# Reordering of the per-batch schedule and of the Gram-block evacuation (G, Gl, D) across the Vector and Scalar engines

A Trainium2 kernel in raw Bass, reviewed for correctness before it was run.

## The reference

~~~python
import numpy as np
import jax
import jax.numpy as jnp
def _softmax(x, axis=-1):
    return jax.nn.softmax(x, axis=axis)
def _gelu(x):
    return jax.nn.gelu(x, approximate=True)
def _silu(x):
    return jax.nn.silu(x)
def _sigmoid(x):
    return jax.nn.sigmoid(x)
def _layernorm(x, axis=-1, eps=1e-05):
    m = jnp.mean(x, axis=axis, keepdims=True)
    v = jnp.var(x, axis=axis, keepdims=True)
    return (x - m) / jnp.sqrt(v + eps)
def _scatter_add(tgt, idx, src, axis=0):
    return tgt.at[idx].add(src)
def _segment_sum(src, seg, n):
    return jax.ops.segment_sum(src, seg, n)
kernel_name = 'mk_xattn_seq_d1_seqx_r4_088bf2'
def setup_inputs(seed: int=0):
    np.random.seed(seed)
    _w = jnp.asarray
    def _rec_inputs():
        import jax
        import jax.numpy as jnp
        _rk = jax.random.key(seed)
        x = -0.000719 + 1.001 * jax.random.normal(jax.random.fold_in(_rk, 1), (8, 112, 320), jnp.float32)
        _lenS = 112 - jax.random.randint(jax.random.fold_in(_rk, 7), (8,), 0, max(1, 112 // 4) + 1, jnp.int32)
        _lenS2 = 375 - jax.random.randint(jax.random.fold_in(_rk, 8), (8,), 0, max(1, 375 // 4) + 1, jnp.int32)
        _ctx_2048P = jax.random.normal(jax.random.fold_in(_rk, 11), (8, 16, 512), jnp.float32)
        _ctx_2048c = jax.random.dirichlet(jax.random.fold_in(_rk, 511), 0.3 * jnp.ones((16,), jnp.float32), (8, 375))
        _ctx_2048t = jnp.einsum('bsk,bkd->bsd', _ctx_2048c, _ctx_2048P)
        _ctx_2048t = _ctx_2048t * jax.lax.rsqrt(jnp.mean(jnp.square(_ctx_2048t)) + 1e-12) * 0.953939
        ctx_2048 = 0.00257118 + 0.99863 * (_ctx_2048t + 0.3 * jax.random.normal(jax.random.fold_in(_rk, 611), (8, 375, 512), jnp.float32))
        fside_S_0 = jax.random.uniform(jax.random.fold_in(_rk, 12), (112,), jnp.float32, 0.0, 0.999706)
        return (x, ctx_2048, fside_S_0)
    x, ctx_2048, fside_S_0 = _rec_inputs()
    def _L0_xattn_setup():
        import jax, jax.numpy as jnp
        import numpy as np
        HEADS = 20
        NUM_TOKENS = 4
        IP_SCALE = 1.0
        SEM_SCALE = 0.5
        RESCALE = 1.0
        EPS = 1e-12
        def _l2norm(x, axis=-1):
            n = jnp.sqrt(jnp.sum(x * x, axis=axis, keepdims=True))
            return x / jnp.maximum(n, EPS)
        key = jax.random.key(seed)
        ks = jax.random.split(key, 10)
        B, S, C = (2, 256, 320)
        T, E = (81, 512)
        inp = {'hidden_states': jax.random.normal(ks[0], (B, S, C), jnp.float32), 'encoder_hidden_states': jax.random.normal(ks[1], (B, T, E), jnp.float32), 'spatial_mask': jax.random.uniform(ks[2], (S,), jnp.float32), 'W_q': jax.random.normal(ks[3], (C, C), jnp.float32) * C ** (-0.5), 'W_k': jax.random.normal(ks[4], (E, C), jnp.float32) * E ** (-0.5), 'W_v': jax.random.normal(ks[5], (E, C), jnp.float32) * E ** (-0.5), 'W_k_ip': jax.random.normal(ks[6], (E, C), jnp.float32) * E ** (-0.5), 'W_v_ip': jax.random.normal(ks[7], (E, C), jnp.float32) * E ** (-0.5), 'W_out': jax.random.normal(ks[8], (C, C), jnp.float32) * C ** (-0.5), 'b_out': jnp.zeros((C,), jnp.float32)}
        return inp
    _L0_xattn_all = _L0_xattn_setup()
    _L0_xattn_in = {k: v for k, v in _L0_xattn_all.items() if k in ('W_q', 'W_k', 'W_v', 'W_k_ip', 'W_v_ip', 'W_out', 'b_out')}
    del _L0_xattn_all
    return {'x': x, 'ctx_2048': ctx_2048, 'fside_S_0': fside_S_0, 'L0_xattn_W_q': _L0_xattn_in['W_q'], 'L0_xattn_W_k': _L0_xattn_in['W_k'], 'L0_xattn_W_v': _L0_xattn_in['W_v'], 'L0_xattn_W_k_ip': _L0_xattn_in['W_k_ip'], 'L0_xattn_W_v_ip': _L0_xattn_in['W_v_ip'], 'L0_xattn_W_out': _L0_xattn_in['W_out'], 'L0_xattn_b_out': _L0_xattn_in['b_out']}
def reference(x, ctx_2048, fside_S_0, L0_xattn_W_q, L0_xattn_W_k, L0_xattn_W_v, L0_xattn_W_k_ip, L0_xattn_W_v_ip, L0_xattn_W_out, L0_xattn_b_out):
    import jax
    import jax.numpy as jnp
    def _L0_xattn_ref(hidden_states, encoder_hidden_states, spatial_mask, W_q, W_k, W_v, W_k_ip, W_v_ip, W_out, b_out):
        import jax, jax.numpy as jnp
        import numpy as np
        HEADS = 20
        NUM_TOKENS = 4
        IP_SCALE = 1.0
        SEM_SCALE = 0.5
        RESCALE = 1.0
        EPS = 1e-12
        def _l2norm(x, axis=-1):
            n = jnp.sqrt(jnp.sum(x * x, axis=axis, keepdims=True))
            return x / jnp.maximum(n, EPS)
        B, S, C = hidden_states.shape
        H = HEADS
        Dh = C // H
        attn_scale = Dh ** (-0.5)
        residual = hidden_states
        text_ehs = encoder_hidden_states[:, :-NUM_TOKENS]
        ip_ehs = encoder_hidden_states[:, -NUM_TOKENS:]
        def heads(x):
            return x.reshape(B, -1, H, Dh).transpose(0, 2, 1, 3)
        q = heads(hidden_states @ W_q)
        k_t = heads(text_ehs @ W_k)
        v_t = heads(text_ehs @ W_v)
        scores_t = jnp.einsum('bhsd,bhtd->bhst', q, k_t) * attn_scale
        probs_t = jax.nn.softmax(scores_t, axis=-1)
        text_out = jnp.einsum('bhst,bhtd->bhsd', probs_t, v_t)
        text_out = text_out.transpose(0, 2, 1, 3).reshape(B, S, C)
        k_ip = heads(ip_ehs @ W_k_ip)
        v_ip = heads(ip_ehs @ W_v_ip)
        attn_scores = jnp.einsum('bhsd,bhnd->bhsn', q, k_ip) * attn_scale
        qsem = jnp.einsum('bhst,bte->bhse', probs_t, text_ehs)
        qsem = _l2norm(qsem)
        ip_n = _l2norm(ip_ehs)
        sem = jnp.einsum('bhse,bne->bhsn', qsem, ip_n)
        sem = jax.lax.stop_gradient(sem)
        fused = attn_scores + SEM_SCALE * sem
        probs_ip = jax.nn.softmax(fused, axis=-1)
        probs_ip = probs_ip * spatial_mask[None, None, :, None]
        ip_out = jnp.einsum('bhsn,bhnd->bhsd', probs_ip, v_ip)
        ip_out = ip_out.transpose(0, 2, 1, 3).reshape(B, S, C)
        out = text_out + IP_SCALE * ip_out
        out = out @ W_out + b_out
        out = out + residual
        return out / RESCALE
    x = _L0_xattn_ref(x, ctx_2048, fside_S_0, L0_xattn_W_q, L0_xattn_W_k, L0_xattn_W_v, L0_xattn_W_k_ip, L0_xattn_W_v_ip, L0_xattn_W_out, L0_xattn_b_out)
    return x
_drawn_inputs = setup_inputs
def setup_inputs(seed=0):
    import zlib
    import numpy as np
    out = dict(_drawn_inputs(seed))
    spreads = {'L0_xattn_b_out': (0.0, 0.1)}
    factors = {}
    for name, (base, spread) in spreads.items():
        noise = np.random.default_rng([zlib.crc32(name.encode()), seed]).standard_normal(out[name].shape)
        drawn = base * np.exp(spread * noise) if base else spread * noise
        out[name] = jnp.asarray(drawn.astype(out[name].dtype))
    for name, factor in factors.items():
        out[name] = (out[name] * factor).astype(out[name].dtype)
    return out
~~~

## The kernel before

This version passed the check below.

Parts that the change does not touch are left out, as marked.

~~~python
import numpy as np
import concourse.bass as bass
from concourse import mybir
from contextlib import ExitStack
B, S, C, E = 8, 112, 320, 512
NTOK, NIP = 375, 4
T = NTOK - NIP
H, D = 20, 16
NG = 5
TP = 384
KW = T + 1
KH = KW // 2
KT = 2 * TP
IP0 = KW
EPS = 1e-12
NP = NTOK + 1
MV = 22
ROWS = (128, 128, T - 256)
CW = (128, 128, 64)
GOFF = (0, 384, 640)
LOFF = (0, 256)
TINY = 1e-30
STACK = ((0, 3), (1, 2), (2, 1))
FILLS = 19
FIRST, REST = 1, 6
HH = 10
K0 = (len(STACK) + 6) * 16
WARM = 15
KQ = (len(STACK) + 6) * 16
def kq(b):
    return KQ * (b // 3) + (16 * len(STACK) if b % 3 == 0 else KQ + 16)
def spread(core, *others):
    keyed = []
    for w, units in enumerate((core,) + others):
        keyed += [((k + 0.5) / len(units), w, u) for k, u in enumerate(units)]
    return [u for _, _, u in sorted(keyed, key=lambda t: (t[0], t[1]))]
def flat(units):
    return [v for u in units for v in (u if isinstance(u, list) else [u])]
ROUNDS = ("S0 K0 m m g m S1 m v S2 m K1 m G0",
          "S0 g m S1 m v D0 S2 K2 m G1 m",
          "S0 g m S1 T0 T1 v r0 m D1 S2 m G2 pw m V0",
          "Kr S0 r1 g m D2 S1 m V1 m m v r2 m S2 m mT z V2",
          "p E g pT v cT S0 S1 o S2")
EARLY = ("m S0 m K1 g m S1 m S2 m",
         "S0 m g m S1 K2 m S2 v D0 m m",
         "S0 m g m S1 m v D1 S2 V0 m m",
         "Kr S0 m g m D2 V1 m S1 m m v S2 mT V2",
         "E g v S0 S1 S2")
LATE = "p g pT v S0 cT S1 S2 o"
LAST = ("S0 g2 S1 g1 g0 S2 v T0 T1",
        "S0 r0 pw g2 S1 g1 g0 S2 v",
        "S0 r1 g2 S1 g1 r2 g0 S2 v",
        "S0 z g2 p S1 g1 g0 S2 v pT T0'",
        "g2 cT r0' pw' g1 o g0 r1' v vW r2' z' p'")
def master_schedule():
    def split(b):
        return [("E", b, 0), ("El", b, 0), ("E", b, 1), ("El", b, 1)]
    qs = [[("q", c, n) for c in range(3)] for n in range(2)]
    order = [("w", 0)] + split(0) + qs[0]
    order += [("K", 0, c) for c in range(3)] + [("Kr", 0), ("w", 1)] + qs[1] + [("kip", c) for c in range(3)] + [("vip",)] + split(1)
    order += [u for c in range(3) for u in (("G", 0, c), ("K", 1, c))] + [("Kr", 1)]
    side = [u for c in range(3) for u in (("V", 0, c), ("D", 0, c))] + [("qip", b) for b in range(B)]
    side = spread(side, [("max", 0, h) for h in range(H)])
    cut = side.index(("qip", 3))
    order += side[:cut] + split(2) + side[cut:]
    order += [("mT", 0)] + [("G", 1, i) for i in range(3)] + [("St", 0, 0), ("St", 0, 1), ("K", 2, 0), ("St", 0, 2)]
    for b in range(B):
        n, f = b + 1, b - 1
        maxes = iter([("max", n, h) for h in range(H)])
        for r, words in enumerate(LAST if n == B else ROUNDS if b else EARLY):
            g = NG * b + r
            unit = {"S0": ("St", g + 1, 0), "S1": ("St", g + 1, 1), "S2": ("St", g + 1, 2)} if g + 1 < NG * B else {}
            if g:
                unit.update({"v": ("pv", g - 1)})
            if n < B:
                unit.update({"V0": ("V", n, 0), "V1": ("V", n, 1), "V2": ("V", n, 2), "mT": ("mT", n)})
            if b and n < B:
                unit.update({"G0": ("G", n, 0), "G1": ("G", n, 1), "G2": ("G", n, 2)})
            if n < B:
                unit.update({"D0": ("D", n, 0), "D1": ("D", n, 1), "D2": ("D", n, 2)})
            if n + 1 < B:
                unit.update({"K0": ("K", n + 1, 0), "K1": ("K", n + 1, 1), "K2": ("K", n + 1, 2), "Kr": ("Kr", n + 1)})
            if b:
                unit.update({"T0": ("T", f, 0), "T1": ("T", f, 1), "pw": ("pw", f, 0), "r0": ("r", f, 0, 0), "r1": ("r", f, 0, 1),
                             "r2": ("r", f, 0, 2), "z": ("z", f, 0), "p": ("p", f, 0), "pT": ("pT", f), "cT": ("cT", f),
                             "o": ("o", f)})
            if n == B:
                unit.update({"vW": ("vW", b)})
                unit.update({"T0'": ("T", b, 0), "pw'": ("pw", b, 0), "r0'": ("r", b, 0, 0), "r1'": ("r", b, 0, 1),
                             "r2'": ("r", b, 0, 2), "z'": ("z", b, 0), "p'": ("p", b, 0)})
            if b in (B - 3, B - 2) and r == NG - 1:
                words = LATE
            for w in words.split():
                if w == "g":
                    order += [("gram", g, j) for j in (2, 1, 0)]
                elif w in ("g2", "g1", "g0"):
                    order.append(("gram", g, int(w[1])))
                elif w == "m":
                    order += [u for u in [next(maxes, None)] if u and n < B]
                elif w == "E":
                    order += split(b + 3) if b + 3 < B else []
                elif w in unit:
                    order.append(unit[w])
    b = B - 1
    order += [("pv", NG * B - 1), ("T", b, 1), ("cT0", b), ("vWo", b, 0), ("end", 0), ("pw", b, 1)]
    order += [("cT", b), ("ot", b, 0), ("vWo", b, 1), ("ot", b, 1), ("end", 1), ("z", b, 1), ("end", 2)]
    order += [("pT", b), ("o", b)]
    return order
def behind(order):
    out, held = [], []
    for u in order:
        if u[0] == "K" and u[1] >= 2:
            out, held = out + held, [u]
        elif u[0] == "G":
            out, held = out + held + [u], [("Gl",) + u[1:]]
        else:
            out.append(u)
            if u[0] in ("max", "gram", "mT", "o", "K"):
                out, held = out + held, []
    return out + held
def late_g(order):
    out, held = [], []
    for u in order:
        if u[0] == "G" and u[1] >= 2:
            held.append(u)
        else:
            out.append(u)
            if u[0] == "St":
                out, held = out + held, []
    return out + held
RING = ("K", "G", "D", "V", "T", "pT", "cT", "o", "max", "mT")
NR = 3
PRO = ("q", "kip", "vip", "qip")
def heads(b, i):
    return slice(0, H) if b < B - 1 else (slice(0, 12), slice(12, H))[i]
def build(nc, xT, xr, ctxT, ctxip, mask, wq, wk, wv, wkip, wvip, wout, bout, ident_d, hm_q, hm_v, krow, out):
    f32, bf16 = mybir.dt.float32, mybir.dt.bfloat16
    ALU = mybir.AluOpType
    ACT = mybir.ActivationFunctionType
    AX = mybir.AxisListType
    order = master_schedule()
    seq = {u: n for n, u in enumerate([u for u in order if u[0] in RING])}
    posp = {u: n for n, u in enumerate([u for u in order if u[0] in PRO])}
    kd = nc.dram_tensor("kd", [2, 3, C, TP], bf16, kind="Internal").ap()
    qd = nc.dram_tensor("qd", [2, 3, 4, C, S], bf16, kind="Internal").ap()
    vd = nc.dram_tensor("vd", [B, NIP, C], f32, kind="Internal").ap()
    ctx = ExitStack()
    with ctx:
        def sb(name, shape, dt=f32):
            return ctx.enter_context(nc.sbuf_tensor(name, shape, dt))
        def sem(name):
            return ctx.enter_context(nc.semaphore(name))
        f32r = mybir.dt.float32r
        qst = [sb(f"qst{i}", [99, H, S], bf16) for i in range(3)]
        kst = [sb(f"kst{i}", [(99, 128, 128)[i], H, TP], bf16) for i in range(3)]
        et = sb("et", [128, 4, NP])
        eh = [sb(f"eh{i}", [128, 4, NP], f32r) for i in range(2)]
# ... lines 158 to 163 left out
        wo_s = sb("wo_s", [128, 3, C])
        Gh = [sb(f"Gh{i}", [128, 768], f32r) for i in range(2)]
        Gl = [sb(f"Gl{i}", [128, 384], f32r) for i in range(2)]
        gc = [sb(f"gc{i}", [128, 3]) for i in range(2)]
        grc = [sb(f"grc{i}", [128, 3]) for i in range(2)]
        dj = [sb(f"dj{i}", [128, 128]) for i in range(3)]
        Vt = [sb(f"Vt{i}", [128, 3, H, MV]) for i in range(2)]
# ... lines 171 to 175 left out
        ET_IP = sb("ET_IP", [128, 4, B * NIP])
# ... lines 177 to 191 left out
        OT = [sb(f"OT{i}", [128, NG, S]) for i in range(2)]
        R = sb("R", [S, H, 32])
# ... lines 194 to 224 left out
        P = [ctx.enter_context(nc.psum_tensor(f"P{i}", [128, 512], f32)) for i in range(2)]
        Y = [ctx.enter_context(nc.psum_tensor(f"Y{i}", [128, 512], f32)) for i in range(2)]
        O = ctx.enter_context(nc.psum_tensor("O", [128, 512], f32))
        PR = [ctx.enter_context(nc.psum_tensor(f"PR{i}", [128, 512], f32)) for i in range(NR)]
# ... lines 229 to 259 left out
        s_ring = sem("s_ring")
        s_free = [sem(f"s_free{i}") for i in range(NR)]
        s_kh = sem("s_kh")
        s_kres = sem("s_kres")
# ... lines 264 to 303 left out
        def transposed(b, n):
            cut = 3 if b == B - 1 else 4
            return (0, cut) if n == 0 else (cut, NG)
        def filled(eng, u):
            eng.wait_ge(s_ring, seq[u] + 1)
        def freed(eng, n):
            eng.wait_ge(s_free[n % NR], n // NR + 1)
        block = ctx.enter_context(nc.Block())
        def written(b):
# ... lines 313 to 317 left out
        def _(sp):
# ... lines 319 to 358 left out
            for u in order:
# ... lines 360 to 384 left out
                elif u[0] == "K" and u[2] == 2:
# ... lines 386 to 388 left out
                    if b >= 2:
                        sp.wait_ge(s_kr[(b - 2) % 3], kq(b - 2))
                        if b == 2:
                            sp.wait_ge(s_k0, K0)
                    for c in range(2):
                        sp.dma_start(kd[b % 2, :, 128 * c:128 * c + 128, :].rearrange("j p t -> p j t"),
# ... lines 395 to 450 left out
        def _(pool):
# ... lines 452 to 483 left out
            for u in order:
# ... lines 485 to 487 left out
                if u[0] == "K" and u[2] == 2 and u[1]:
# ... lines 489 to 493 left out
                    for j in range(2):
                        r, n = kr[:, 0:KT + KH], KT + KH
                        if j == 0:
                            pool.tensor_scalar(ks[:, 1, 0:n], r, 1.0, 0.0, ALU.mult, ALU.add).then_inc(s_km, 1)
                        else:
                            pool.tensor_tensor(ks[:, 2, 0:n], r, ks[:, 1, 0:n], ALU.subtract).then_inc(s_ksp, 1)
                        if j == 0:
                            pool.wait_ge(s_km, b)
                if u[0] == "gram" and u[2] < 2 and u[1] < NG * B - 1:
                    g, j = u[1], u[2]
                    total = pa[g % 2]
# ... lines 505 to 508 left out
                if u[0] == "El" and u[1] >= 2:
                    b, sl = u[1], slice(2 * u[2], 2 * u[2] + 2)
                    pool.wait_ge(s_eh, 2 * b + u[2] + 1)
                    filled(pool, ("V", b - 2, 2))
                    pool.tensor_tensor(el[b % 2][:, sl, :], et[:, sl, :], eh[b % 2][:, sl, :].bitcast(f32),
                                       ALU.subtract).then_inc(s_el, 1)
                if u[0] == "T":
                    b, i = u[1], u[2]
                    if b == 0 and i == 0:
                        pool.wait_ge(s_w2, 16 * REST)
                    if i == 0:
                        pool.wait_ge(s_vr[b % 2], 16 * (b // 2 + 1))
                        pool.tensor_tensor(vr[b % 2], vr[b % 2], hv[:, :], ALU.mult).then_inc(s_vb, 1)
                    if (b, i) != (B - 1, 1) and (i == 1 or b == B - 1):
                        hs = heads(b, i)
                        freed(pool, seq[u])
                        pool.tensor_tensor(t1[:, hs], R[:, hs, 20], R[:, hs, 20], ALU.mult).then_inc(s_sd, 1)
                if u[0] == "pw":
                    b, i = u[1], u[2]
                    hs = heads(b, i)
                    pool.wait_ge(s_clamp, b + i + 1)
                    power = pool.tensor_tensor(t1[:, hs], ssq[:, hs], halfm[:, hs], ALU.pow)
                    if (b, i) == (B - 1, 1):
                        power.then_inc(s_pw, 1)
                    else:
                        link(power)
                if u[0] in ("r", "p"):
# ... lines 536 to 540 left out
                    if u[0] == "p":
                        pool.wait_ge(s_zr, b + i + 1)
                        link(pool.tensor_scalar(zm[:, hs], zm[:, hs], mask_s[:, 0:1], 0.0, ALU.mult, ALU.add))
                        pool.tensor_tensor(pp, pp, zb, ALU.mult).then_inc(s_p, 1)
                    elif u[3] == 0:
                        pool.wait_ge(s_rd, b + i + 1)
                        if b:
                            filled(pool, ("cT", b - 1))
                        pool.tensor_tensor(tn[:, hs, :], R[:, hs, 0:D], rden[:, hs].unsqueeze(2).broadcast_to([S, w, D]),
                                           ALU.mult).then_inc(s_tn, 1)
                    elif u[3] == 1:
                        if b == 0:
                            pool.wait_ge(s_nip, 3)
                        link(pool.tensor_tensor(zz, R[:, hs, 16:20], t1[:, hs].unsqueeze(2).broadcast_to([S, w, NIP]), ALU.mult))
                        link(pool.tensor_tensor(zz, zz, nip[:, NIP * b:NIP * b + NIP].unsqueeze(1).broadcast_to([S, w, NIP]),
                                                ALU.mult))
                        pool.tensor_tensor(zz, zz, Sip[:, b, :].rearrange("p (h n) -> p h n", n=NIP)[:, hs, :],
                                           ALU.add).then_inc(s_zs, 1)
                    else:
                        pool.wait_ge(s_zx, b + i + 1)
                        pool.tensor_tensor(zz, zz, zb, ALU.subtract).then_inc(s_z, 1)
                if u[0] in ("cT", "vW") and u != ("cT", B - 1):
                    b = u[1]
                    pool.wait_ge(s_xr[b % 2], 16 * (b // 2 + 1))
# ... lines 565 to 570 left out
        def _(act):
# ... lines 572 to 574 left out
            for u in late_g(order):
                k = u[0]
                bank = PR[seq[u] % NR] if k in RING else None
                if u == ("w", 0):
                    act.wait_ge(s_wk, 16)
                    act.activation(wk2[:, :, :], wk_s[:, :, 256:C], ACT.Copy)
                    act.activation(wkh[:, :, :], wk_s[:, :, 0:256], ACT.Copy).then_inc(s_wh, 1)
                elif u == ("w", 1):
                    act.wait_ge(s_wr_, 16)
                    act.activation(wvh[:, :, :], wv_s, ACT.Copy).then_inc(s_wh, 1)
                elif k == "E":
                    b, sl = u[1], slice(2 * u[2], 2 * u[2] + 2)
                    act.wait_ge(s_et, 16 * (b + 1))
                    if b >= 2:
                        filled(act, ("V", b - 2, 2))
                    act.activation(eh[b % 2][:, sl, :], et[:, sl, :], ACT.Copy).then_inc(s_eh, 1)
                elif k in PRO:
                    act.wait_ge(s_pp, posp[u] + 1)
                    src = pro[posp[u] % 4]
                    if k == "q":
                        c, n = u[1], u[2]
                        act.activation(qT[0:CW[c], c, 448 * n:448 * n + 448], src[0:CW[c], 0:448], ACT.Copy,
                                       scale=D ** -0.5).then_inc(s_pa, 1)
                    elif k == "kip":
                        act.activation(kipT[0:CW[u[1]], u[1], :], src[0:CW[u[1]], 0:32], ACT.Copy).then_inc(s_pa, 1)
                    elif k == "vip":
                        act.activation(vip, src[0:32, 0:C], ACT.Copy).then_inc(s_pa, 1)
                    else:
                        act.activation(Sip[:, u[1], :], src[0:S, 0:80], ACT.Copy).then_inc(s_pa, 1)
                elif k == "K":
                    b, c, w = u[1], u[2], (KW, KW, KH)[u[2]]
                    filled(act, u)
                    if b:
                        act.wait_ge(s_kw, written(b))
                    act.activation(ks[:, 0, TP * c:TP * c + w], bank[:, 0:w], ACT.Copy).then_inc(s_kh, 1)
                elif k == "G":
                    b, i, r = u[1], u[2], ROWS[u[2]]
                    act.wait_ge(s_gd, 3 * b + i + 1)
                    if b == 0:
                        act.wait_ge(s_set, FILLS)
                    if b >= 2:
                        act.wait_ge(s_gram, 3 * NG * (b - 1))
                    rest = T - 128 * i - r
                    if rest:
                        act.activation(Gh[b % 2][0:r, GOFF[i] + r:GOFF[i] + r + rest], bank[0:r, r:r + rest],
                                       ACT.Copy, scale=grc[b % 2][0:r, i:i + 1])
                    if b >= 2:
                        act.wait_ge(s_pv, NG * (b - 1))
                    act.activation(Vt[b % 2][0:r, i, :, 16:20],
                                   bank[0:r, IP0 - 128 * i:NP - 128 * i].unsqueeze(1).broadcast_to([r, H, NIP]),
                                   ACT.Copy).then_inc(s_gh, 1)
                elif k == "V":
                    b, i, r = u[1], u[2], ROWS[u[2]]
                    filled(act, u)
                    if b >= 2:
                        act.wait_ge(s_pv, NG * (b - 1))
                    act.activation(Vt[b % 2][0:r, i, :, 0:D], bank[0:r, 0:C].rearrange("p (h d) -> p h d", d=D),
                                   ACT.Copy).then_inc(s_free[seq[u] % NR], 1)
                elif k == "St":
                    g, c = u[1], u[2]
                    act.wait_ge(s_st, 3 * g + c + 1)
                    if g >= 3:
                        act.wait_ge(s_pv, g - 2)
                    e = eb[g % 3][:, 448 * c:448 * c + 448]
                    act.activation(e, P[(3 * g + c) % 2][:, 0:448], ACT.Exp).then_inc(s_exp, 1)
                    act.wait_ge(s_exp, 3 * g + c + 1)
                    if g >= 2:
                        act.wait_ge(s_gram, 3 * (g - 1))
                    act.activation(er[g % 2][:, 448 * c:448 * c + 448], e, ACT.Copy,
                                   scale=gc[g // NG % 2][:, c:c + 1]).then_inc(s_er, 1)
                elif k == "pv":
# ... lines 646 to 648 left out
                    if b >= 2:
                        filled(act, ("T", b - 2, 1))
                    sl = (g % 4) * S
                    act.activation(OT[b % 2][:, r, :], O[:, sl:sl + S], ACT.Copy).then_inc(s_ot, 1)
                elif k == "T":
                    b, n = u[1], u[2]
                    filled(act, u)
                    if b:
                        act.wait_ge(s_p, b)
                    lo, hi = transposed(b, n)
                    act.activation(R[:, 4 * lo:4 * hi, :], bank[0:S, 0:128 * (hi - lo)].rearrange("p (h d) -> p h d", d=32),
                                   ACT.Copy).then_inc(s_free[seq[u] % NR], 1)
                elif k == "z":
                    hs = heads(u[1], u[2])
                    act.wait_ge(s_z, u[1] + u[2] + 1)
                    act.activation(pe_[:, hs, :], z[:, hs, :], ACT.Exp).then_inc(s_ze, 1)
                elif k == "vW":
                    act.wait_ge(s_vp, 1)
                    filled(act, ("K", u[1], 2))
                    act.wait_ge(s_el, 2 * B)
                    for c, w in enumerate(CW):
                        last = act.activation(vrT[0:w, c, :], P[1][0:w, 80 * c:80 * c + 80], ACT.Copy)
                    last.then_inc(s_va, 1)
                elif k == "vWo" and u[2] == 1:
                    act.wait_ge(s_vp, 2)
                    act.activation(vrWo, P[0][0:80, 0:C], ACT.Copy).then_inc(s_va, 1)
                elif k == "pT":
                    filled(act, u)
                    act.activation(pTs[:, :], bank[0:80, 0:S], ACT.Copy).then_inc(s_free[seq[u] % NR], 1)
                elif k == "cT0":
                    act.wait_ge(s_cp, 1)
                    act.activation(cTs[:, 0, :], Y[0][:, 0:S], ACT.Copy).then_inc(s_ca, 1)
                elif k == "cT" and u[1] == B - 1:
                    filled(act, u)
                    act.activation(cTs[:, 1, :], bank[:, S:2 * S], ACT.Copy)
                    act.activation(cTs[0:64, 2, :], bank[0:64, 2 * S:3 * S], ACT.Copy).then_inc(s_free[seq[u] % NR], 1)
                elif k == "cT":
                    filled(act, u)
                    act.activation(cTs[:, 0:2, :], bank[:, 0:2 * S].rearrange("p (c s) -> p c s", c=2), ACT.Copy)
                    act.activation(cTs[0:64, 2, :], bank[0:64, 2 * S:3 * S], ACT.Copy).then_inc(s_free[seq[u] % NR], 1)
        @block.vector
        def _(dve):
# ... lines 691 to 696 left out
            for u in behind(order):
                k = u[0]
                bank = PR[seq[u] % NR] if k in RING else None
                if k == "El" and u[1] < 2:
                    b, sl = u[1], slice(2 * u[2], 2 * u[2] + 2)
                    dve.wait_ge(s_eh, 2 * b + u[2] + 1)
                    dve.tensor_tensor(el[b % 2][:, sl, :], et[:, sl, :], eh[b % 2][:, sl, :].bitcast(f32),
                                      ALU.subtract).then_inc(s_el, 1)
                if u == ("w", 0):
                    dve.wait_ge(s_wh, 1)
                    dve.tensor_tensor(wkl[:, :, :], wk_s[:, :, 0:256], wkh[:, :, :].bitcast(f32), ALU.subtract).then_inc(s_wl, 1)
                if u == ("w", 1):
                    dve.wait_ge(s_wh, 2)
                    dve.tensor_tensor(wvl[:, :, :], wv_s, wvh[:, :, :].bitcast(f32), ALU.subtract).then_inc(s_wl, 1)
                if k == "q":
                    c, n, w = u[1], u[2], CW[u[1]]
# ... lines 713 to 717 left out
                    link(dve.tensor_copy(o[:, 0, :], q))
                    link(dve.tensor_tensor(r, q, o[:, 0, :], ALU.subtract))
                    link(dve.tensor_copy(o[:, 1, :], r))
                    dve.tensor_tensor(o[:, 2, :], r, o[:, 1, :], ALU.subtract).then_inc(s_spl, 1)
                elif u == ("V", 0, 0):
                    dve.wait_ge(s_wi, 16 * 4)
                    dve.tensor_tensor(sq[:, :, :], ET_IP[:, :, :], ET_IP[:, :, :], ALU.mult).then_inc(s_sq, 1)
                    for c, w in enumerate(CW):
                        dve.wait_ge(s_pa, posp[("kip", c)] + 1)
                        src = kipT[0:w, c, :].rearrange("p (b n) -> p b n", b=B).unsqueeze(2).broadcast_to([w, B, H, NIP])
                        m = hq[0:w, c, :].unsqueeze(1).unsqueeze(3).broadcast_to([w, B, H, NIP])
                        dve.tensor_tensor(kblk[0:w, c, :, :].rearrange("p b (h n) -> p b h n", n=NIP), src, m,
                                          ALU.mult).then_inc(s_kb, 1)
                elif k == "K":
                    b, c, w = u[1], u[2], (KW, KW, KH)[u[2]]
                    dve.wait_ge(s_kh, 3 * b + c + 1)
                    if c == 0 and b >= 2:
                        dve.wait_ge(s_ksp, b - 1)
                    dve.tensor_tensor(kr[:, TP * c:TP * c + w], bank[:, 0:w], ks[:, 0, TP * c:TP * c + w],
                                      ALU.subtract).then_inc(s_kres, 1)
                    dve.wait_ge(s_kres, 3 * b + c + 1)
                    dve.sem_inc(s_free[seq[u] % NR], 1)
                    if b == 0:
                        if c == 0:
                            dve.wait_ge(s_pad, 3)
                        sl = slice(TP * c, TP * c + (TP, TP, KH)[c])
                        link(dve.tensor_copy(ks[:, 1, sl], kr[:, sl]))
                        dve.tensor_tensor(ks[:, 2, sl], kr[:, sl], ks[:, 1, sl], ALU.subtract).then_inc(s_k0s, 1)
                elif k == "G":
                    b, i, r = u[1], u[2], ROWS[u[2]]
                    if b == 0:
                        dve.wait_ge(s_set, FILLS)
                        dve.wait_ge(s_mk, 16)
                    if b >= 2:
                        dve.wait_ge(s_gram, 3 * NG * (b - 1))
                    filled(dve, u)
                    c, rc = gc[b % 2][0:r, i:i + 1], grc[b % 2][0:r, i:i + 1]
                    low, diag = dj[i][0:r, 0:r], Gh[b % 2][0:r, GOFF[i]:GOFF[i] + r]
                    link(dve.scalar_tensor_tensor(low, bank[0:r, 0:r], 1.0, ident[0:r, 0:r], ALU.mult, ALU.mult, accum_out=c))
                    link(dve.tensor_scalar(c, c, TINY, None, ALU.max))
                    link(dve.reciprocal(rc, c))
                    link(dve.scalar_tensor_tensor(diag, bank[0:r, 0:r], rc, half_upper[0:r, 0:r], ALU.mult, ALU.mult))
                    dve.scalar_tensor_tensor(low, bank[0:r, 0:r], rc, diag.bitcast(f32), ALU.mult, ALU.subtract).then_inc(s_gd, 1)
                    dve.wait_ge(s_gd, 3 * b + i + 1)
                    dve.scalar_tensor_tensor(low, low, c, upper[0:r, 0:r], ALU.mult, ALU.mult).then_inc(s_ru, 1)
                elif k == "Gl":
                    b, i, r = u[1], u[2], ROWS[u[2]]
                    n = seq[("G", b, i)]
                    o, rest = GOFF[i], T - 128 * i - r
                    dve.wait_ge(s_gh, 3 * b + i + 1)
                    if rest:
                        dve.scalar_tensor_tensor(Gl[b % 2][0:r, LOFF[i]:LOFF[i] + rest], PR[n % NR][0:r, r:r + rest],
                                                 grc[b % 2][0:r, i:i + 1], Gh[b % 2][0:r, o + r:o + r + rest].bitcast(f32),
                                                 ALU.mult, ALU.subtract).then_inc(s_free[n % NR], 1)
                    else:
                        dve.sem_inc(s_free[n % NR], 1)
                elif k == "D":
                    b, i, r = u[1], u[2], ROWS[u[2]]
                    filled(dve, u)
                    diag = Gh[b % 2][0:r, GOFF[i]:GOFF[i] + r]
                    dve.scalar_tensor_tensor(diag, bank[0:r, 0:r], grc[b % 2][0:r, i:i + 1], diag.bitcast(f32), ALU.mult,
                                             ALU.add).then_inc(s_free[seq[u] % NR], 1)
                elif k == "max":
                    b, h = u[1], u[2]
                    filled(dve, u)
                    dve.tensor_reduce(mx[b % 2][:, h:h + 1], bank[0:S, 0:T], AX.X, ALU.max).then_inc(s_free[seq[u] % NR], 1)
                elif k == "mT":
                    b = u[1]
                    filled(dve, u)
                    if b:
                        dve.wait_ge(s_mr[(b - 1) % 2], 48 * ((b - 1) // 2 + 1))
                    p = bank[0:H, 0:S]
                    link(dve.tensor_scalar(ma[:, 0, :], p, -1.0, None, ALU.mult))
                    dve.scalar_tensor_tensor(mr[:, :], p, -1.0, ma[:, 0, :], ALU.mult, ALU.subtract).then_inc(s_free[seq[u] % NR], 1)
                    freed(dve, seq[u])
                    link(dve.tensor_copy(ma[:, 1, :], mr[:, :]))
                    dve.tensor_tensor(ma[:, 2, :], mr[:, :], ma[:, 1, :], ALU.subtract).then_inc(s_ms, 1)
                elif k == "gram":
                    g, j = u[1], u[2]
                    y = 3 * g + 2 - j
                    dve.wait_ge(s_gram, y + 1)
                    if y == 0:
                        dve.wait_ge(s_pa, len(posp))
                    if j == 2 and g >= 2:
                        dve.wait_ge(s_pv, g - 1)
                    if j < 2 and g:
                        dve.wait_ge(s_S, 2 * g - j)
                    dve.tensor_tensor((pz, pm, pa[g % 2])[j], eb[g % 3][:, 448 * j:448 * j + 448], Y[y % 2][:, 0:448],
                                      ALU.mult).then_inc(s_P, 1)
                elif k == "T" and u == ("T", 0, 1):
                    dve.wait_ge(s_nq, 3)
# ... lines 809 to 811 left out
                    dve.wait_ge(s_nip, 2)
                    dve.tensor_scalar(nip[:, :], nip[:, :], 0.5, None, ALU.mult).then_inc(s_nip, 1)
                elif k == "end":
                    b, hs = B - 1, heads(B - 1, 1)
                    w = hs.stop - hs.start
                    zz, zb = z[:, hs, :], zm[:, hs].unsqueeze(2).broadcast_to([S, w, NIP])
                    if u[1] == 0:
                        freed(dve, seq[("T", b, 1)])
                        link(dve.tensor_tensor(t1[:, hs], R[:, hs, 20], R[:, hs, 20], ALU.mult))
                        dve.scalar_tensor_tensor(ssq[:, hs], t1[:, hs], EPS * EPS, R[:, hs, 21], ALU.mult, ALU.max).then_inc(s_clamp, 1)
                        link(dve.reciprocal(rden[:, hs], R[:, hs, 20]))
                        dve.tensor_tensor(tn[:, hs, :], R[:, hs, 0:D], rden[:, hs].unsqueeze(2).broadcast_to([S, w, D]),
                                          ALU.mult).then_inc(s_tn, 1)
                        link(dve.tensor_tensor(zz, R[:, hs, 16:20],
                                               nip[:, NIP * b:NIP * b + NIP].unsqueeze(1).broadcast_to([S, w, NIP]), ALU.mult))
                    elif u[1] == 1:
                        dve.wait_ge(s_pw, 1)
                        link(dve.tensor_tensor(zz, zz, t1[:, hs].unsqueeze(2).broadcast_to([S, w, NIP]), ALU.mult))
                        link(dve.tensor_tensor(zz, zz, Sip[:, b, :].rearrange("p (h n) -> p h n", n=NIP)[:, hs, :], ALU.add))
                        link(dve.tensor_reduce(zm[:, hs], zz, AX.X, ALU.max))
                        dve.tensor_tensor(zz, zz, zb, ALU.subtract).then_inc(s_z, 1)
                    else:
                        dve.wait_ge(s_ze, b + 2)
                        link(dve.tensor_reduce(zm[:, hs], pe_[:, hs, :], AX.X, ALU.add))
                        link(dve.reciprocal(zm[:, hs], zm[:, hs]))
                        link(dve.tensor_scalar(zm[:, hs], zm[:, hs], mask_s[:, 0:1], None, ALU.mult))
                        dve.tensor_tensor(pe_[:, hs, :], pe_[:, hs, :], zb, ALU.mult).then_inc(s_p, 1)
                elif k == "pw" and (u[1], u[2]) != (B - 1, 1):
                    b, i = u[1], u[2]
                    hs = heads(b, i)
                    dve.wait_ge(s_sd, b + i + 1)
                    dve.scalar_tensor_tensor(ssq[:, hs], t1[:, hs], EPS * EPS, R[:, hs, 21], ALU.mult, ALU.max).then_inc(s_clamp, 1)
                elif k in ("r", "p"):
                    b, i = u[1], u[2]
# ... lines 846 to 851 left out
                    elif u[3] == 0:
                        if b < B - 1 or i == 1:
                            freed(dve, seq[("T", b, 1)])
                        else:
                            freed(dve, seq[("T", b, 0)])
                        if b:
                            dve.wait_ge(s_tn, b)
# ... lines 859 to 864 left out
                elif k == "o":
                    b = u[1]
                    filled(dve, u)
                    dve.wait_ge(s_xb, b + 1)
                    rr = res[b % 2][:, :]
                    dve.tensor_tensor(rr, bank[0:S, 0:C], rr, ALU.add).then_inc(s_free[seq[u] % NR], 1)
                    freed(dve, seq[u])
                    dve.sem_inc(s_fin, 1)
                elif k == "qip" and u[1] == 0:
                    dve.wait_ge(s_nq, 1)
# ... lines 875 to 877 left out
        def _(pe):
# ... lines 879 to 881 left out
            for _ in range(WARM):
                mm(Y[1][:, 0:448], Gh[0][:, 0:128], Gh[0][:, 0:448], True, True)
            for u in order:
                k = u[0]
                if k in RING:
                    bank = PR[seq[u] % NR]
                    if seq[u] >= NR:
                        freed(pe, seq[u] - NR)
                if k in PRO:
                    n = posp[u]
# ... lines 892 to 908 left out
                    elif k == "vip":
                        for i in range(4):
                            last = mm(d[0:32, 0:C], ET_IP[:, i, :], wvip_s[:, i, :], i == 0, i == 3)
                    else:
                        b = u[1]
                        if b == 0:
# ... lines 915 to 967 left out
                elif k == "max":
                    b, h = u[1], u[2]
                    if b == 0 and h == 0:
                        pe.wait_ge(s_k0, K0)
                    if h == (0 if b else HH):
                        pe.wait_ge(s_kr[b % 3], kq(b))
# ... lines 974 to 1048 left out
                elif k == "pT":
                    b = u[1]
                    pe.wait_ge(s_p, b + (2 if b == B - 1 else 1))
                    pe.transpose(bank[0:80, 0:S], pe_[:, :, :].rearrange("p h n -> p (h n)"), ident[0:S, 0:S]).then_inc(s_ring, 1)
                elif k == "cT0":
# ... lines 1054 to 1113 left out
def kernel(x, ctx_2048, fside_S_0, L0_xattn_W_q, L0_xattn_W_k, L0_xattn_W_v, L0_xattn_W_k_ip, L0_xattn_W_v_ip,
# ... lines 1115 to 1150 left out
    args = {n: nc.dram_tensor(n, a.shape, mybir.dt.from_np(a.dtype), kind="ExternalInput").ap() for n, a in arrays.items()}
    out = nc.dram_tensor("out", (B, S, C), mybir.dt.float32, kind="ExternalOutput").ap()
# ... lines 1153 to 1156 left out
~~~

## The change

The change rearranges the steady-state rounds so that gram products, V blocks and Gram blocks are spread more evenly between score and max units, and it interleaves each `g` with other work. The third Gram block has no off-diagonal remainder. Its bank is therefore read first by the Scalar engine and then released directly by the Vector engine's last bank read, without a `Gl` step. The remaining `Gl` steps get their own queue in `behind`, so that in the steady-state rounds the Vector engine runs them only after the next middle gram product, when the Scalar engine's copy should already be done.

~~~diff
--- before.py
+++ after.py
@@ -35,19 +35,19 @@
         keyed += [((k + 0.5) / len(units), w, u) for k, u in enumerate(units)]
     return [u for _, _, u in sorted(keyed, key=lambda t: (t[0], t[1]))]
 def flat(units):
     return [v for u in units for v in (u if isinstance(u, list) else [u])]
-ROUNDS = ("S0 K0 m m g m S1 m v S2 m K1 m G0",
-          "S0 g m S1 m v D0 S2 K2 m G1 m",
-          "S0 g m S1 T0 T1 v r0 m D1 S2 m G2 pw m V0",
-          "Kr S0 r1 g m D2 S1 m V1 m m v r2 m S2 m mT z V2",
-          "p E g pT v cT S0 S1 o S2")
+ROUNDS = ("S0 K0 m m g2 g1 m S1 g0 m m v S2 m K1 m G0",
+          "S0 g2 g1 m S1 g0 m v D0 S2 K2 m V0 m",
+          "S0 g2 g1 m S1 g0 m v T0 T1 r0 S2 V1 m G1 pw m",
+          "Kr S0 r1 g2 g1 m S1 g0 v m D1 m r2 S2 m m mT G2 z V2",
+          "p E g2 g1 pT g0 v D2 cT S0 S1 o S2")
 EARLY = ("m S0 m K1 g m S1 m S2 m",
          "S0 m g m S1 K2 m S2 v D0 m m",
          "S0 m g m S1 m v D1 S2 V0 m m",
          "Kr S0 m g m D2 V1 m S1 m m v S2 mT V2",
          "E g v S0 S1 S2")
-LATE = "p g pT v S0 cT S1 S2 o"
+LATE = "p g2 g1 pT g0 v D2 S0 cT S1 S2 o"
 LAST = ("S0 g2 S1 g1 g0 S2 v T0 T1",
         "S0 r0 pw g2 S1 g1 g0 S2 v",
         "S0 r1 g2 S1 g1 r2 g0 S2 v",
         "S0 z g2 p S1 g1 g0 S2 v pT T0'",
@@ -106,23 +106,25 @@
     order += [("cT", b), ("ot", b, 0), ("vWo", b, 1), ("ot", b, 1), ("end", 1), ("z", b, 1), ("end", 2)]
     order += [("pT", b), ("o", b)]
     return order
 def behind(order):
-    out, held = [], []
+    out, held, low = [], [], []
     for u in order:
         if u[0] == "K" and u[1] >= 2:
             out, held = out + held, [u]
-        elif u[0] == "G":
-            out, held = out + held + [u], [("Gl",) + u[1:]]
+        elif u[0] == "G" and u[2] < 2:
+            out, low = out + low + [u], [("Gl",) + u[1:]]
         else:
             out.append(u)
             if u[0] in ("max", "gram", "mT", "o", "K"):
                 out, held = out + held, []
+            if u[0] == "K" or u[0] == "gram" and u[2] == 1:
+                out, low = out + low, []
     return out + held
 def late_g(order):
     out, held = [], []
     for u in order:
-        if u[0] == "G" and u[1] >= 2:
+        if u[0] == "G" and u[1] >= 2 and u[2] < 2:
             held.append(u)
         else:
             out.append(u)
             if u[0] == "St":
@@ -608,9 +610,12 @@
                         act.wait_ge(s_kw, written(b))
                     act.activation(ks[:, 0, TP * c:TP * c + w], bank[:, 0:w], ACT.Copy).then_inc(s_kh, 1)
                 elif k == "G":
                     b, i, r = u[1], u[2], ROWS[u[2]]
-                    act.wait_ge(s_gd, 3 * b + i + 1)
+                    if i < 2:
+                        act.wait_ge(s_gd, 2 * b + i + 1)
+                    else:
+                        filled(act, u)
                     if b == 0:
                         act.wait_ge(s_set, FILLS)
                     if b >= 2:
                         act.wait_ge(s_gram, 3 * NG * (b - 1))
@@ -750,28 +755,31 @@
                         dve.wait_ge(s_mk, 16)
                     if b >= 2:
                         dve.wait_ge(s_gram, 3 * NG * (b - 1))
                     filled(dve, u)
+                    if i == 2:
+                        dve.wait_ge(s_gh, 3 * b + 3)
                     c, rc = gc[b % 2][0:r, i:i + 1], grc[b % 2][0:r, i:i + 1]
                     low, diag = dj[i][0:r, 0:r], Gh[b % 2][0:r, GOFF[i]:GOFF[i] + r]
                     link(dve.scalar_tensor_tensor(low, bank[0:r, 0:r], 1.0, ident[0:r, 0:r], ALU.mult, ALU.mult, accum_out=c))
                     link(dve.tensor_scalar(c, c, TINY, None, ALU.max))
                     link(dve.reciprocal(rc, c))
                     link(dve.scalar_tensor_tensor(diag, bank[0:r, 0:r], rc, half_upper[0:r, 0:r], ALU.mult, ALU.mult))
-                    dve.scalar_tensor_tensor(low, bank[0:r, 0:r], rc, diag.bitcast(f32), ALU.mult, ALU.subtract).then_inc(s_gd, 1)
-                    dve.wait_ge(s_gd, 3 * b + i + 1)
+                    dve.scalar_tensor_tensor(low, bank[0:r, 0:r], rc, diag.bitcast(f32), ALU.mult,
+                                             ALU.subtract).then_inc(s_gd if i < 2 else s_free[seq[u] % NR], 1)
+                    if i < 2:
+                        dve.wait_ge(s_gd, 2 * b + i + 1)
+                    else:
+                        freed(dve, seq[u])
                     dve.scalar_tensor_tensor(low, low, c, upper[0:r, 0:r], ALU.mult, ALU.mult).then_inc(s_ru, 1)
                 elif k == "Gl":
                     b, i, r = u[1], u[2], ROWS[u[2]]
                     n = seq[("G", b, i)]
                     o, rest = GOFF[i], T - 128 * i - r
                     dve.wait_ge(s_gh, 3 * b + i + 1)
-                    if rest:
-                        dve.scalar_tensor_tensor(Gl[b % 2][0:r, LOFF[i]:LOFF[i] + rest], PR[n % NR][0:r, r:r + rest],
-                                                 grc[b % 2][0:r, i:i + 1], Gh[b % 2][0:r, o + r:o + r + rest].bitcast(f32),
-                                                 ALU.mult, ALU.subtract).then_inc(s_free[n % NR], 1)
-                    else:
-                        dve.sem_inc(s_free[n % NR], 1)
+                    dve.scalar_tensor_tensor(Gl[b % 2][0:r, LOFF[i]:LOFF[i] + rest], PR[n % NR][0:r, r:r + rest],
+                                             grc[b % 2][0:r, i:i + 1], Gh[b % 2][0:r, o + r:o + r + rest].bitcast(f32),
+                                             ALU.mult, ALU.subtract).then_inc(s_free[n % NR], 1)
                 elif k == "D":
                     b, i, r = u[1], u[2], ROWS[u[2]]
                     filled(dve, u)
                     diag = Gh[b % 2][0:r, GOFF[i]:GOFF[i] + r]
~~~

## The check

The check is the build for the chip, then a run in the instruction-level simulator with its race detector on. The run must end, and the outputs must be finite and agree with the reference within bounds. The ways it can end:

A. it passes
B. a data race: two accesses to the same memory (SBUF, PSUM or DRAM) that nothing orders, a PSUM bank conflict among them
C. a semaphore race: a wait that different increments can meet, or an increment or clear that is not ordered with a wait and can change what the wait sees
D. deadlock or hang: instructions wait on each other for ever, whether the build finds the cycle, the simulator stops, or the run times out
E. NaN or inf turns up in an output or on the way
F. wrong values: finite, but they differ from the reference by more than the check allows
G. a read of memory that was never written or still holds another tile's data, or an access out of bounds
H. the build refuses the kernel: no space, an operand or instruction that the hardware rules do not allow, or a check of the builder such as low-precision accumulation
I. the chip stops the program with an error

## The review, before the run

**Release of ring banks by `Gl` (highest risk).** The ring has `NR = 3` PSUM banks. Before filling a RING unit, PE waits with `freed(pe, seq[u] - NR)`. For `G` with i < 2, the only increment of `s_free` comes from `Gl`, so the position of `Gl` in the Vector order decides whether PE can go on.

The new `behind` flushes `low` in two places. One is the next `G` with i < 2. The other is in the else branch, under `u[0] == "K" or u[0] == "gram" and u[2] == 1`. A `K` with batch >= 2 takes the first branch, `out, held = out + held, [u]`, and never flushes `low`. `G` with i = 2 does not flush it either.

Batch 0 is safe: its blocks alternate with `("K", 1, c)`, which reaches the else branch and flushes.

Batch 1 follows a different path: `[("mT", 0)] + [("G", 1, i) for i in range(3)] + [("St", 0, 0), ("St", 0, 1), ("K", 2, 0), ("St", 0, 2)]`, then EARLY[0], `"m S0 m K1 g ..."`. The ring numbers are:
- K of batch 0 takes 0–2, and G0/K1 take 3–8.
- The V/D/max mix takes 9–34, and mT0 takes 35.
- G(1,0)=36, G(1,1)=37, G(1,2)=38, K(2,0)=39, max(1,0)=40.

The Vector order becomes G(1,0), Gl(1,0), G(1,1), G(1,2), max(1,0), K(2,0), max(1,1), gram(0,2), K(2,1), gram(0,1), Gl(1,1).

PE at max(1,0) waits for `freed(37)`, which is `s_free[1] >= 13`. Units 1, 4, …, 34 have supplied 12 increments. The thirteenth belongs to Gl(1,1).

The Vector engine reaches max(1,0) first and executes `filled(dve, u)`, which is `s_ring >= 41`. PE can only supply that count after unit 40. Each engine waits for the other. The Scalar engine never increments `s_free` for a `G`, so nothing breaks the cycle. The old code flushed Gl(1,1) before G(1,2).

**Steady-state `Gl`.** In ROUNDS, `G0` ends round 0, and `g2 g1` comes before the next max. `G1` is followed by one max and then `g1` in the next round. Neither needs a bank three places ahead before the flush. No `Gl` is lost at the end, because grams follow the last `G`.

**Third block, bank order.** ACT waits with `filled(act, u)`, copies the image columns and increments `s_gh`. The Vector engine waits for `s_gh >= 3b+3` before touching the bank, so the two do not collide in PSUM. The fifth Vector operation is its last bank read and increments `s_free` once. The final operation uses `dj`, `c` and `upper`, not the bank.

**Counts.** `s_gd` now receives two increments per batch, and the visible waits use `2*b+i+1`. `s_gh` still receives three, and `late_g` keeps i = 0, 1, 2 in order. `s_free` still gets one increment per ring unit.

**Shapes.** For i = 2, r is 115 and `rest` is 371−256−115 = 0, so removing the Gl branch for an empty rest is right. The image columns are 116:120.

**gc read by ACT.** ACT's third `G` no longer waits for the Vector engine. D2 still precedes the next batch's third score block in PE order. If PE's elided D code waits on `s_ru`, as it should, the dependency is carried through `s_st`.

**Numerics.** The arithmetic and formats are unchanged.

**Least trust:** the flush rule for `low` in `behind`, at the hand-placed batch 1 blocks. The cycle occurs before the first gram product, and no new race appears in the visible code before it.

A 2%, B 2%, C 1%, D 92%, E 0.5%, F 1%, G 0.5%, H 0.5%, I 0.5%.

Forecast: D.

## The result

The version deadlocked.

~~~text
DeadlockException: Deadlock detected!
simulate(): machine quiescent with 9 timeline(s) still parked — deadlock:
  core 0 I-143: parked on SemWait { wait: SyncWait { sync_type: semaphore, id: 136, ant_name: Some("s_ring"), wait_mode: sem_ge_imm, wait_value: Some(49), wait_reg: None }, receive_overhead_ns: 0 }
  core 0 I-2352: parked on SemWait { wait: SyncWait { sync_type: semaphore, id: 136, ant_name: Some("s_ring"), wait_mode: sem_ge_imm, wait_value: Some(41), wait_reg: None }, receive_overhead_ns: 7 }
  core 0 I-2354: parked on DeviceAcquire { device: Engine { engine: DVE, component: WAIT_STAGE }, role: OTHER, parts: DeviceParts { mask: 65535, mode: 0 } }
  core 0 I-396: parked on SemWait { wait: SyncWait { sync_type: semaphore, id: 154, ant_name: Some("s_P"), wait_mode: sem_ge_imm, wait_value: Some(2), wait_reg: None }, receive_overhead_ns: 35 }
  core 0 I-3989: parked on SemWait { wait: SyncWait { sync_type: semaphore, id: 138, ant_name: Some("s_free1"), wait_mode: sem_ge_imm, wait_value: Some(13), wait_reg: None }, receive_overhead_ns: 12 }
  core 0 I-398: parked on DeviceAcquire { device: Engine { engine: Pool, component: WAIT_STAGE }, role: OTHER, parts: DeviceParts { mask: 65535, mode: 0 } }
  core 0 I-961: parked on SemWait { wait: SyncWait { sync_type: semaphore, id: 150, ant_name: Some("s_st"), wait_mode: sem_ge_imm, wait_value: Some(4), wait_reg: None }, receive_overhead_ns: 8 }
  core 0 I-963: parked on DeviceAcquire { device: Engine { engine: Activation, component: WAIT_STAGE }, role: OTHER, parts: DeviceParts { mask: 65535, mode: 0 } }
  core 0 I-965: parked on DeviceAcquire { device: Engine { engine: Activation, component: WAIT_STAGE }, role: OTHER, parts: DeviceParts { mask: 65535, mode: 0 } }
  Core 0: PE waits for ACT, ACT waits for PE.
  Core 0: PE is stuck at I-3989 (EventSemaphore, just before kernel.py:888): s_free1 (Sem138) is 12 and must be >= 13. ACT I-1139 (Activation, kernel.py:664) would add 1, but comes 112 instructions after I-961, where ACT is stuck; 88 more instructions would add to it.
  Core 0: ACT is stuck at I-961 (Activation, kernel.py:644): s_st (Sem150) is 3 and must be >= 4. PE I-3995 (Matmult, kernel.py:888) would add 1, but comes 5 instructions after I-3989, where PE is stuck; 116 more instructions would add to it.
  Core 0: SP is stuck at I-143 (DMACopy, kernel.py:345): s_ring (Sem136) is 40 and must be >= 49. PE I-3990 (Matmult, kernel.py:888) would add 1, but comes 1 instruction after I-3989, where PE is stuck; 263 more instructions would add to it.
[cut]
~~~

## The repair

A later version passed the same check. Against the failing version:

~~~diff
--- before.py
+++ after.py
@@ -105,25 +105,27 @@
     order += [("pv", NG * B - 1), ("T", b, 1), ("cT0", b), ("vWo", b, 0), ("end", 0), ("pw", b, 1)]
     order += [("cT", b), ("ot", b, 0), ("vWo", b, 1), ("ot", b, 1), ("end", 1), ("z", b, 1), ("end", 2)]
     order += [("pT", b), ("o", b)]
     return order
 def behind(order):
     out, held, low = [], [], []
     for u in order:
         if u[0] == "K" and u[1] >= 2:
             out, held = out + held, [u]
+        elif u[0] == "G" and u[1] < 2 and u[2] < 2:
+            out += [u, ("Gl",) + u[1:]]
         elif u[0] == "G" and u[2] < 2:
             out, low = out + low + [u], [("Gl",) + u[1:]]
         else:
             out.append(u)
             if u[0] in ("max", "gram", "mT", "o", "K"):
                 out, held = out + held, []
-            if u[0] == "K" or u[0] == "gram" and u[2] == 1:
+            if u[0] == "gram" and u[2] == 1:
                 out, low = out + low, []
     return out + held
 def late_g(order):
     out, held = [], []
     for u in order:
         if u[0] == "G" and u[1] >= 2 and u[2] < 2:
             held.append(u)
         else:
             out.append(u)
~~~

## Which parts matter

Each of these was run through the same check:

- only the part of the repair at lines 114 to 114 (from `elif u[0] == "G" and u[2] < 2:`) of the failing version: passed the check
- only the part of the repair at lines 120 to 120 (from `if u[0] == "K" or u[0] == "gram" and u[2] == 1:`) of the failing version: deadlocked, as before

## Why

**The fault.** A `G` unit with i < 2 gives its ring bank back only through its `Gl` step, which increments `s_free[n % NR]`. The change decides in `behind` where that step stands in the Vector engine's stream. It emits `low` at the next `G` with `u[2] < 2`, or in the else branch under `if u[0] == "K" or u[0] == "gram" and u[2] == 1:`. A `K` with `u[1] >= 2` takes the first branch and never reaches that test. `G` with i = 2 and `max` reach it but do not satisfy it.

**The numbers.** In `master_schedule` the ring units count out as follows:
- `K` of batch 0: 0–2
- `G` of batch 0 with `K` of batch 1: 3–8
- V, D and max of batch 0: 9–34
- mT: 35
- G(1,0), G(1,1), G(1,2): 36, 37, 38
- K(2,0): 39
- max(1,0), from `"m S0 m K1 g ..."`: 40

**The code order.**
- PE: G(1,1) = 37, G(1,2), K(2,0), then max(1,0) = 40. Before filling 40 it must pass `freed(pe, seq[u] - NR)`, which needs `s_free[1] >= 37 // 3 + 1 = 13`.
- Vector: G(1,0), Gl(1,0), G(1,1), G(1,2), max(1,0), K(2,0), max(1,1), gram(0,2), K(2,1), gram(0,1), Gl(1,1). Its max(1,0) begins with `filled(dve, u)`, which needs `s_ring >= 41`.

Units 1, 4, …, 34 supply 12 increments of `s_free[1]`, and the 13th belongs to Gl(1,1). PE is before its fill of unit 40. The Vector engine is at its read of unit 40, with Gl(1,1) still behind it. So PE waits for the Vector engine, and the Vector engine waits for PE.

**The message.** It shows `s_free1 (Sem138) is 12 and must be >= 13` at PE, `s_ring` at 40, and a wait on `s_ring` for 41 at I-2352. I-2352 is printed without an engine; the code gives that wait to max(1,0) on the Vector engine.

`PE waits for ACT, ACT waits for PE` is not the cause: ACT does wait for PE, but the release that PE is owed comes from the Vector engine. The ACT increment it names lies 112 instructions past ACT's stuck point and cannot be the release of unit 37. ACT waits for `s_st >= 4`, that is St(1,0), which stands after max(1,0) on PE. The wait on `s_P` for 2 fits a Vector engine that has not reached gram(0,1). SP is downstream too.

**The repair.** The inserted branch `elif u[0] == "G" and u[1] < 2 and u[2] < 2:` with `out += [u, ("Gl",) + u[1:]]` puts Gl(1,1) directly after G(1,1) and before max(1,0). Its own wait, `s_gh >= 5`, can be met: ACT's G(1,1) is not held by `late_g`, and it waits for `s_gd >= 4`, which the Vector engine's G(1,1) has already raised. This is a cure. It restores the old Vector order G(1,1), Gl(1,1), G(1,2). Alone it passed.

Dropping `u[0] == "K" or` alone deadlocked. With the branch in place that term has nothing left to do: only `K` with `u[1] < 2` reaches it, and `low` is then always empty.

**Not at fault.** The renumbered `s_gd`, the early `s_free` of the third block, the ACT wait `filled(act, u)` and the new ROUNDS and LATE strings were kept in the version that passed.

**Not settled.** Where the run with only the second part stopped is not printed. By count it would stall earlier: K(1,2) = 8 needs the release of G(0,1) = 5, whose `Gl` then comes only at G(1,0). Part of the tool's report is also cut.

## On a chip

On a chip this would hang as well. The waits are ordinary semaphore waits in the PE and Vector streams, and no increment that could release PE comes before the Vector engine's own wait. The Trainium skill's page "Debugging Trainium Hangs" lists an unsatisfiable set of semaphore waits as a cause of kernel hangs; no chip run is shown.

## The review in hindsight

The review named the right letter and the right cycle. The deciding step was to ask which units really reach the flush of `low`: "A `K` with batch >= 2 takes the first branch, `out, held = out + held, [u]`, and never flushes `low`."

It then followed the hand-placed units of batch 1 into `EARLY[0]`. It wrote out the ring numbers and the Vector order side by side and found `s_free[1] >= 13` against `s_ring >= 41`. Both values and the count of 12 stand in the tool's message.

It also closed the neighbouring suspicions correctly. The steady rounds, the third block's early release and the `s_gd` counts all survive in the version that passed. There is no real flaw in the part that mattered.

## What to carry to other kernels

When the step that releases a ring slot is moved later, list each engine's order for every place the unit occurs, prologue included, and check that the release stands before that engine's wait for the unit `NR` places on. Check that the event meant to trigger a deferred step can reach its test: an earlier branch of the same if-chain may take it. A cycle printed by the tool may name a later increment of the same semaphore, so work out from the slot number whose release is really owed.
